# A change to a kernel

A Trainium2 kernel in raw Bass. Each change is traced through the code before it is run; then its result is given, and at the end why.

## The inputs

From the reference program:

~~~python
kernel_name = 'mk_adaln_attn_ffn_d1_seqx_r4_7d7228'
~~~

The reference program's inputs, by name, type and shape:

~~~text
x: float32 [4, 512, 256]
cond_512: float32 [4, 128]
L0_cond_down_project: float32 [256, 64]
L0_cond_down_gamma: float32 [128, 64]
L0_cond_down_beta: float32 [128, 64]
L0_cond_up_project: float32 [64, 256]
L0_cond_up_gamma: float32 [128, 256]
L0_cond_up_beta: float32 [128, 256]
L0_attn_Wp: float32 [256, 40]
L0_attn_bp: float32 [40]
L0_attn_Wv: float32 [256, 256]
L0_attn_Wo: float32 [256, 256]
L0_cond2_W_dec: float32 [128, 7710]
L0_cond2_b_dec: float32 [7710]
L0_cond2_V: float32 [30, 256]
L0_ffn_gate_w: float32 [8, 256]
L0_ffn_expert_w: float32 [8, 256, 256]
~~~

## The kernel

This version passes the check below.

~~~python
from contextlib import ExitStack
import concourse.bass as bass
from concourse import mybir
F32 = mybir.dt.float32
ALU = mybir.AluOpType
ACT = mybir.ActivationFunctionType
AX_X = mybir.AxisListType.X
P = 128
B, T, D = 4, 512, 256
TT = T // P
DC = D // P
HD = 64
H, DEPTH = 8, 5
DH = D // H
NF = 2 ** DEPTH
HG = 4
NG = H // HG
K = 30
KP = 32
E = 8
CW = 2 * P
U_COLS = D * K // 4
U_PIECE = U_COLS // 4
ROWS = 2 * CW
WARM = 8
PAIRS = [(g, 0, ((0, 0, 256), (1, 128, 128)), True, True, True) for g in range(NG)]
for _g in range(NG):
    PAIRS += [(_g, 1, ((0, 256, 256), (1, 256, 256)), False, True, False),
              (_g, 1, ((2, 256, 256), (3, 384, 128)), True, False, True)]
BP = len(PAIRS)
ALL = B * BP
BC = 2 * NG
def pair(p):
    return p // BP, PAIRS[p % BP]
def chunk(p):
    return sum(pair(i)[1][5] for i in range(p))
def width(p):
    return sum(n for _, _, n in pair(p)[1][2])
def masks(p):
    return sum(pair(i)[1][3] for i in range(p + 1))
def opening(p):
    return pair(p)[1][1] == 1 and pair(p)[1][4]
def adds(p):
    return sum(opening(i) for i in range(p + 1))
ALL_T, FIRST, SECOND = (0, 1, 2, 3), (0, 1), (2, 3)
def part(b, ts):
    return 1 if ts == FIRST else b + 2
def features(b, ts):
    return [("bias", b, ts), ("tanh", b, ts), ("feat", b, ts)]
PROLOGUE = [("gdn", (0,)), ("gup", 0), ("down", 0), ("gdn", (1, 2, 3)), ("up", 0, 0), ("up", 0, 1), ("gup", 1),
            ("VL", 0, 0), ("VL", 0, 1), *features(0, FIRST), ("VL", 0, 2), ("VL", 0, 3), ("bias", 0, SECOND),
            ("phi", 0, 0, FIRST), ("phi", 0, 1, FIRST), ("tanh", 0, SECOND), ("scores", 0), ("feat", 0, SECOND),
            ("down", 1)]
EARLY_BANK = {("gdn", (0,)): 0, ("gup", 0): 1, ("down", 0): 2, ("gdn", (1, 2, 3)): 3, ("up", 0, 0): 4, ("up", 0, 1): 5,
              ("gup", 1): 0, ("VL", 0, 0): 1, ("VL", 0, 1): 2, ("VL", 0, 2): 4, ("VL", 0, 3): 5,
              ("phi", 0, 0, FIRST): 1, ("phi", 0, 1, FIRST): 2}
def after_scores(b):
    n1, prv = b + 1, b - 1
    gaps = [[] for _ in range(BP)]
    if n1 < B:
        gaps[0] += [("up", n1, 0), ("up", n1, 1)]
        gaps[4] += [("phi", n1, 0, ALL_T), ("phi", n1, 1, ALL_T)]
    if b == 0:
        gaps[0] = [("phi", b, 0, SECOND), ("phi", b, 1, SECOND)] + gaps[0]
        gaps[1] += [("U", 0)]
        gaps[2] += [("VL", n1, 2), ("VL", n1, 3)] + features(n1, ALL_T)
        gaps[3] += [("U", 2)]
        gaps[5] += [("gup", 3), ("Uadd",)]
    elif n1 < B:
        gaps[1] += [("zs", prv, ALL_T), ("zo", prv, 0), ("zo", prv, 1), ("VL", n1, 0), ("VL", n1, 1)]
        gaps[2] += [("VL", n1, 2), ("VL", n1, 3)]
    else:
        gaps[1] += [("zs", prv, ALL_T), ("zo", prv, 0), ("zo", prv, 1)]
        gaps[4] += [("zs", b, FIRST), ("zo", b, 0)]
    if prv >= 0:
        gaps[3] += [("zoT", prv, 0), ("zoT", prv, 1)]
    return gaps
def after_context(b):
    n1, n2, prv = b + 1, b + 2, b - 1
    gaps = [[] for _ in range(BP)]
    if b == 0:
        gaps[0] += [("gup", n2)]
        gaps[1] += [("VL", n1, 0), ("VL", n1, 1)]
        gaps[2] += [("U", 1)]
        gaps[3] += [("Q",), ("U", 3)]
        gaps[4] += [("G", 0), ("ubT",)]
        gaps[5] += [("G", 1), ("down", n2), ("WoU",)]
    else:
        gaps[0] += [("zT", prv, ALL_T)]
        gaps[3] += [("out", prv, 0)]
        gaps[4] += [("out", prv, 1)]
        gaps[5] += [("out", prv, 2)]
    if b >= 1 and n1 < B:
        gaps[2] += features(n1, ALL_T)
    if prv >= 1:
        gaps[1] += [("out", prv - 1, 3)]
    if b >= 1 and n2 < B:
        gaps[5] += [("down", n2)]
    if b == B - 1:
        gaps[2] += [("zT", b, FIRST)]
        gaps[5] = [("zoT", b, 0), ("out", prv, 2), ("out", prv, 3)]
    return gaps
ORDER = list(PROLOGUE)
for _b in range(B):
    for _i, (_a, _c) in enumerate(zip(after_scores(_b), after_context(_b))):
        _p = _b * BP + _i
        if _p + 1 < ALL:
            ORDER += [("scores", _p + 1)]
        ORDER += _a + [("context", _p)]
        ORDER += _c
        if _p + 1 < ALL and opening(_p + 1):
            ORDER += [("add", _p + 1)]
ORDER += [("zT", B - 1, SECOND), ("out", B - 1, 0), ("zs", B - 1, SECOND), ("zo", B - 1, 1),
          ("out", B - 1, 1), ("zoT", B - 1, 1), ("out", B - 1, 2), ("out", B - 1, 3)]
NO_BANK = ("scores", "context", "add", "bias", "tanh", "feat", "Uadd", "zo")
EARLY = 6
WORK, _turns, _late = {}, [0] * EARLY, 0
for _n, _s in enumerate(s for s in ORDER if s[0] not in NO_BANK):
    if _s in EARLY_BANK:
        _k = EARLY_BANK[_s]
    else:
        _k, _late = 1 - _late % 2, _late + 1
    WORK[_s] = (_n, _k, _turns[_k])
    _turns[_k] += 1
EARLY_TURNS = [sum(k == i for k in EARLY_BANK.values()) for i in range(EARLY)]
def build(nc, x_tr, first, lift, vl, mix, bp, W_dec, b_dec, expert_tr, out_tr):
    with ExitStack() as ctx:
        def sb(name, shape, dt=F32):
            return ctx.enter_context(nc.sbuf_tensor(name, shape, dt))
        def ps(name, shape, dt=F32):
            return ctx.enter_context(nc.psum_tensor(name, shape, dt))
        def sem(name):
            return ctx.enter_context(nc.semaphore(name))
        first_sb = sb("first_sb", [P, KP + 2 * HD + DC * HD])
        cond_c = first_sb[:, 0:KP]
        gam_dn = first_sb[:, KP:KP + 2 * HD]
        dproj = first_sb[:, KP + 2 * HD:].rearrange("p (c h) -> p c h", c=DC)
        lift_sb = sb("lift_sb", [P, 3 * D])
        gam_up = lift_sb[:, 0:2 * D]
        uproj = lift_sb[:, 2 * D:3 * D]
        w_vl = sb("w_vl", [P, DC, D + H * DEPTH])
        mix_sb = sb("mix_sb", [P, 2 * DC * D + D + DC * P + DC * E])
        wo = mix_sb[:, 0:DC * D].rearrange("p (c n) -> p c n", c=DC)
        wo_t = mix_sb[:, DC * D:2 * DC * D].rearrange("p (c n) -> p c n", c=DC)
        v4 = mix_sb[:, 2 * DC * D:2 * DC * D + D]
        wt = mix_sb[:, 2 * DC * D + D:]
        bp_b = sb("bp_b", [P, H * DEPTH])
        wdec = sb("wdec", [P, (D + 1) * K])
        bdec = sb("bdec", [P, DC, K])
        bdec_row = sb("bdec_row", [B, K])
        ex_t = sb("ex_t", [P, E, DC, D])
        ident = sb("ident", [P, P])
        level = sb("level", [P, HG, NF])
        level_d = sb("level_d", [P, HG * NF])
        rootc = sb("rootc", [P, 1])
        ones = sb("ones", [P, DH])
        rank8 = sb("rank8", [P, TT, E])
        cond_b = sb("cond_b", [P, B, P])
        w_dn = sb("w_dn", [P, B, DC, HD])
        w_up = sb("w_up", [P, B, D])
        u_row = sb("u_row", [P, U_COLS + K])
        u_raw = sb("u_raw", [P, DC, B, K])
        u_w = sb("u_w", [P, DC, B, KP])
        ub_row = sb("ub_row", [B, TT, KP])
        ub_col = sb("ub_col", [P, B])
        wo_u = sb("wo_u", [P, DC, B * KP])
        q_bd = sb("q_bd", [P, TT, E])
        tiles = sb("tiles", [P, 2, HG, CW])
        gexp = sb("gexp", [P, 2, D])
        x_t = sb("x_t", [P, B, DC, T])
        act_t = sb("act_t", [P, T // 2])
        h_t = sb("h_t", [P, DC, T])
        v_sb = sb("v_sb", [P, 2, TT, D + H * DEPTH])
        logit = sb("logit", [P, TT, H * DEPTH])
        sign = sb("sign", [P, TT * H, DEPTH])
        feat = sb("feat", [P, TT * H, NF])
        phi_t = sb("phi_t", [P, 2, NG, T])
        prob = sb("prob", [P, 2, HG, ROWS])
        rden = sb("rden", [P, CW])
        ctx_t = sb("ctx_t", [P, 2, NG, T])
        z_t = sb("z_t", [P, P])
        z_nat = sb("z_nat", [P, TT, KP])
        smax = sb("smax", [P, TT])
        kmax = sb("kmax", [P, TT])
        hit = sb("hit", [P, TT, E])
        key = sb("key", [P, TT, E])
        pick = sb("pick", [P, TT, E])
        zo = sb("zo", [P, TT, E, KP])
        zo_t = sb("zo_t", [P, 2, T])
        u_dram = nc.dram_tensor("u_scratch", (B, D * K), F32, kind="Internal").ap()
        s_ps = ps("s_ps", [P, HG, ROWS])
        c_ps = [ps(f"c_ps{i}", [P, 2 * CW]) for i in range(2)]
        work = [ps(f"work{i}", [P, T]) for i in range(2)]
        work += [s_ps[:, h, :] for h in range(HG)]
        ld_first, ld_lift, ld_vl, ld_bp, ld_mix, ld_wdec, ld_bdec, ld_ex = [
            sem("ld_" + n) for n in ("first", "lift", "vl", "bp", "mix", "wdec", "bdec", "ex")]
        ld_x = [sem(f"ld_x{b}") for b in range(B)]
        ident_ready = sem("ident_ready")
        consts = sem("consts")
        wide_ready = sem("wide_ready")
        rootc_ready = sem("rootc_ready")
        filled = sem("filled")
        emptied = [sem(f"emptied{i}") for i in range(EARLY)]
        logit_ready = sem("logit_ready")
        sign_ready = sem("sign_ready")
        feat_ready = sem("feat_ready")
        scored = sem("scored")
        exped = sem("exped")
        masked = sem("masked")
        summed = sem("summed")
        added = sem("added")
        ctx_ready = sem("ctx_ready")
        u_stored = sem("u_stored")
        u_moved = sem("u_moved")
        u_ready = sem("u_ready")
        zo_ready = sem("zo_ready")
        chain_v = sem("chain_v")
        chain_p = sem("chain_p")
        stored = sem("stored")
        def full(eng, step):
            eng.wait_ge(filled, WORK[step][0] + 1)
        def done(eng, step):
            eng.wait_ge(emptied[WORK[step][1]], WORK[step][2] + 1)
        def bank(step):
            return work[WORK[step][1]]
        def empty(step):
            return emptied[WORK[step][1]]
        block = ctx.enter_context(nc.Block())
        @block.sync
        def _(sp):
            sp.dma_start(first_sb[:], first).then_inc(ld_first, 16)
            sp.dma_start(x_t[:, 0, 0], x_tr[0, 0:P]).then_inc(ld_x[0], 16)
            sp.dma_start(w_vl[:], vl.rearrange("p (c n) -> p c n", c=DC)).then_inc(ld_vl, 16)
            sp.dma_start(wdec[0:P // 2], W_dec[0:P // 2]).then_inc(ld_wdec, 16)
            sp.dma_start(mix_sb[:], mix).then_inc(ld_mix, 16)
            sp.dma_start(x_t[:, 2], x_tr[2].rearrange("(c p) t -> p c t", p=P)).then_inc(ld_x[2], 16)
            for s in ORDER:
                if s == ("U", 3):
                    done(sp, s)
                    for j in range(4):
                        sp.dma_start(u_dram[:, U_COLS * j:U_COLS * (j + 1)], u_row[KP * j:KP * j + B, 0:U_COLS]
                                     ).then_inc(u_stored, 16)
                    sp.wait_ge(u_stored, 16 * 4)
                    for c in range(DC):
                        sp.dma_start(u_raw[:, c], u_dram[:, P * K * c:P * K * (c + 1)].rearrange(
                            "b (p k) -> p b k", k=K)).then_inc(u_moved, 16)
                elif s[0] == "out":
                    _, b, i = s
                    c, half = i % DC, slice(CW * (i // DC), CW * (i // DC + 1))
                    done(sp, s)
                    sp.dma_start(out_tr[b, P * c:P * (c + 1), half], x_t[:, b, c, half]).then_inc(stored, 16)
            sp.wait_ge(stored, 16 * TT * B)
        @block.gpsimd
        def _(pool):
            nc.gpsimd.memset(ident[:], 0.0).then_inc(chain_p, 1)
            pool.wait_ge(chain_p, 1)
            nc.gpsimd.affine_select(out=ident[:], in_=ident[:], compare_op=ALU.not_equal, fill=1.0, base=0,
                                    pattern=[[-1, P]], channel_multiplier=1).then_inc(ident_ready, 1)
            for m in range(DEPTH + 1):
                lo, hi = (0, 1) if m == 0 else (2 ** (m - 1), 2 ** m)
                c = (2.0 ** (1 - max(m, 1)) - 2.0 ** -DEPTH) / DEPTH
                nc.gpsimd.memset(level[:, :, lo:hi], c ** 0.5)
            for e in range(E):
                nc.gpsimd.memset(rank8[:, :, e:e + 1], float(E - e))
            nc.gpsimd.memset(feat[:, :, 0:1], 1.0)
            nc.gpsimd.memset(ones[:], 1.0)
            nc.gpsimd.memset(q_bd[:], 0.0)
            nc.gpsimd.memset(u_w[:], 0.0)
            nc.gpsimd.memset(ub_row[:], 0.0).then_inc(consts, 1)
            pool.dma_start(bp_b[:], bp.rearrange("(a n) -> a n", a=1).broadcast_to([P, H * DEPTH])
                           ).then_inc(ld_bp, 16)
            pool.dma_start(bdec[:], b_dec[0:D * K].rearrange("(c p k) -> p c k", p=P, k=K)).then_inc(ld_bdec, 16)
            pool.dma_start(bdec_row[:], b_dec[D * K:].rearrange("(a k) -> a k", a=1).broadcast_to([B, K])
                           ).then_inc(ld_bdec, 16)
            for s in ORDER:
                if s[0] == "scores" and pair(s[1])[1][3]:
                    p = s[1]
                    pool.wait_ge(exped, p + 1)
                    tri = prob[:, p % 2].rearrange("p h (s q) -> p h s q", s=2)[:, :, :, 0:P]
                    nc.gpsimd.affine_select(out=tri, in_=tri, compare_op=ALU.is_ge, fill=0.0, base=0,
                                            pattern=[[0, HG], [0, 2], [1, P]], channel_multiplier=-1
                                            ).then_inc(masked, 1)
                elif s[0] == "zo" and s[1] < B - 1:
                    _, b, hf = s
                    done(pool, ("zs", b, ALL_T))
                    for t in (2 * hf, 2 * hf + 1):
                        ins = nc.gpsimd.tensor_tensor(zo[:, t], z_nat[:, t:t + 1, :].broadcast_to([P, E, KP]),
                                                      pick[:, t, :].unsqueeze(2).broadcast_to([P, E, KP]), ALU.mult)
                    ins.then_inc(zo_ready, 1)
        @block.scalar
        def _(act):
            act.dma_start(x_t[:, 0, 1], x_tr[0, P:2 * P]).then_inc(ld_x[0], 16)
            act.dma_start(lift_sb[:], lift).then_inc(ld_lift, 16)
            act.dma_start(x_t[:, 1], x_tr[1].rearrange("(c p) t -> p c t", p=P)).then_inc(ld_x[1], 16)
            act.dma_start(wdec[P // 2:P], W_dec[P // 2:P]).then_inc(ld_wdec, 16)
            act.dma_start(ex_t[:], expert_tr.rearrange("e (c p) f -> p e c f", p=P)).then_inc(ld_ex, 16)
            act.dma_start(x_t[:, 3], x_tr[3].rearrange("(c p) t -> p c t", p=P)).then_inc(ld_x[3], 16)
            for s in ORDER:
                if s[0] == "scores":
                    p = s[1]
                    act.wait_ge(scored, p + 1)
                    if p >= 2:
                        act.wait_ge(summed, p - 1)
                        if opening(p - 2):
                            act.wait_ge(added, adds(p - 2))
                    nc.scalar.activation(prob[:, p % 2, :, 0:width(p)], s_ps[:, :, 0:width(p)], ACT.Exp
                                         ).then_inc(exped, 1)
                elif s[0] == "down":
                    full(act, s)
                    nc.scalar.activation(act_t[:], bank(s)[:, 0:T // 2], ACT.Relu).then_inc(empty(s), 1)
                elif s[0] == "VL":
                    _, b, t = s
                    full(act, s)
                    nc.scalar.copy(v_sb[:, b % 2, t, :], bank(s)[:, 0:D + H * DEPTH]).then_inc(empty(s), 1)
                elif s[0] == "tanh":
                    _, b, ts = s
                    act.wait_ge(logit_ready, part(b, ts))
                    if b >= 1:
                        act.wait_ge(feat_ready, part(b, ts) - 1)
                    nc.scalar.activation(sign[:, H * ts[0]:H * (ts[-1] + 1)],
                                         logit[:, ts[0]:ts[-1] + 1].rearrange("p t (h l) -> p (t h) l", l=DEPTH),
                                         ACT.Tanh, scale=0.5).then_inc(sign_ready, 1)
                elif s[0] == "phi" and s[2] == 0:
                    _, b, g, ts = s
                    tok = slice(P * ts[0], P * (ts[-1] + 1))
                    if b == 0:
                        act.wait_ge(rootc_ready, 1)
                    full(act, s)
                    nc.scalar.activation(phi_t[:, b % 2, g, tok], bank(s)[:, tok], ACT.Copy, scale=rootc[:]
                                         ).then_inc(empty(s), 1)
                elif s[0] == "zT":
                    _, b, ts = s
                    rows = slice(KP * ts[0], KP * (ts[-1] + 1))
                    if b == 0:
                        done(act, ("ubT",))
                    full(act, s)
                    nc.scalar.activation(z_t[rows, :], bank(s)[rows, 0:P], ACT.Identity, bias=ub_col[rows, b:b + 1]
                                         ).then_inc(empty(s), 1)
                elif s[0] == "zoT":
                    full(act, s)
                    nc.scalar.copy(zo_t[:, :, CW * s[2]:CW * (s[2] + 1)], bank(s)[:].rearrange("p (e t) -> p e t", e=2)
                                   ).then_inc(empty(s), 1)
        @block.vector
        def _(dve):
            links = [0]
            def link(ins):
                links[0] += 1
                ins.then_inc(chain_v, 1)
                dve.wait_ge(chain_v, links[0])
            def normalise(m):
                b, g, half = m // BC, m % NG, m % BC // NG
                if m >= 1:
                    dve.wait_ge(ctx_ready, m)
                link(nc.vector.reciprocal(rden[:], c_ps[m % 2][:, CW:2 * CW]))
                nc.vector.tensor_tensor(ctx_t[:, b % 2, g, CW * half:CW * (half + 1)], c_ps[m % 2][:, 0:CW], rden[:],
                                        ALU.mult).then_inc(ctx_ready, 1)
            dve.wait_ge(ld_first, 16)
            nc.vector.tensor_copy(cond_b[:], cond_c[:, 0:B].unsqueeze(2).broadcast_to([P, B, P])).then_inc(wide_ready, 1)
            dve.wait_ge(consts, 1)
            dve.wait_ge(ident_ready, 1)
            link(nc.vector.tensor_tensor(level_d[:], level[:].rearrange("p h f -> p (h f)"), ident[:], ALU.mult))
            nc.vector.reduce_sum(rootc[:], level_d[:], AX_X).then_inc(rootc_ready, 1)
            for s in ORDER:
                kind = s[0]
                if kind == "gdn":
                    g = bank(s)[:].rearrange("p (b n) -> p b n", b=B)
                    full(dve, s)
                    bs, n = slice(s[1][0], s[1][-1] + 1), len(s[1])
                    link(nc.vector.tensor_tensor(w_dn[:, bs], dproj[:].unsqueeze(1).broadcast_to([P, n, DC, HD]),
                                                 g[:, bs, 0:HD].unsqueeze(2).broadcast_to([P, n, DC, HD]), ALU.mult))
                    nc.vector.tensor_tensor(w_dn[:, bs], w_dn[:, bs],
                                            g[:, bs, HD:2 * HD].unsqueeze(2).broadcast_to([P, n, DC, HD]), ALU.add
                                            ).then_inc(empty(s), 1)
                elif kind == "gup":
                    b = s[1]
                    dve.wait_ge(ld_lift, 16)
                    full(dve, s)
                    link(nc.vector.tensor_tensor(w_up[:, b, :], uproj[:], bank(s)[:, 0:D], ALU.mult))
                    nc.vector.tensor_tensor(w_up[:, b, :], w_up[:, b, :], bank(s)[:, D:2 * D], ALU.add
                                            ).then_inc(empty(s), 1)
                elif kind == "up":
                    _, b, j = s
                    full(dve, s)
                    half = slice(T // 2 * j, T // 2 * (j + 1))
                    nc.vector.tensor_tensor(h_t[:, :, half], bank(s)[:].rearrange("p (c t) -> p c t", c=DC),
                                            x_t[:, b, :, half], ALU.add).then_inc(empty(s), 1)
                elif kind == "bias":
                    _, b, ts = s
                    span = slice(ts[0], ts[-1] + 1)
                    if ts == FIRST:
                        dve.wait_ge(ld_bp, 16)
                    if b >= 1:
                        dve.wait_ge(sign_ready, part(b, ts) - 1)
                    done(dve, ("VL", b, ts[-1]))
                    nc.vector.tensor_tensor(logit[:, span], v_sb[:, b % 2, span, D:],
                                            bp_b[:].unsqueeze(1).broadcast_to([P, len(ts), H * DEPTH]), ALU.add
                                            ).then_inc(logit_ready, 1)
                elif kind == "phi" and s[2] == 1:
                    _, b, g, ts = s
                    tok = slice(P * ts[0], P * (ts[-1] + 1))
                    full(dve, s)
                    nc.vector.tensor_scalar(phi_t[:, b % 2, g, tok], bank(s)[:, tok], rootc[:], None, op0=ALU.mult
                                            ).then_inc(empty(s), 1)
                elif kind == "Q":
                    full(dve, s)
                    for j in range(TT):
                        ins = nc.vector.tensor_copy(q_bd[KP * j:KP * j + KP, j, :], bank(s)[KP * j:KP * j + KP, 0:E])
                    ins.then_inc(empty(s), 1)
                elif kind == "U":
                    m = s[1]
                    if m == 3:
                        dve.wait_ge(ld_bdec, 32)
                        full(dve, s)
                        nc.vector.tensor_tensor(ub_row[:, :, 0:K],
                                                bank(s)[0:B, U_PIECE:U_PIECE + K].unsqueeze(1).broadcast_to([B, TT, K]),
                                                bdec_row[:].unsqueeze(1).broadcast_to([B, TT, K]), ALU.add)
                    full(dve, s)
                    nc.vector.tensor_copy(u_row[:, U_PIECE * m:U_PIECE * (m + 1)], bank(s)[:, 0:U_PIECE]
                                          ).then_inc(empty(s), 1)
                elif kind == "ubT":
                    full(dve, s)
                    nc.vector.tensor_copy(ub_col[:], bank(s)[:, 0:B]).then_inc(empty(s), 1)
                elif kind == "Uadd":
                    dve.wait_ge(u_moved, 16 * DC)
                    for c in range(DC):
                        ins = nc.vector.tensor_tensor(u_w[:, c, :, 0:K], u_raw[:, c],
                                                      bdec[:, c:c + 1, :].broadcast_to([P, B, K]), ALU.add)
                    ins.then_inc(u_ready, 1)
                elif kind == "WoU":
                    full(dve, s)
                    nc.vector.tensor_copy(wo_u[:].rearrange("p c n -> p (c n)"), bank(s)[:, 0:DC * P]
                                          ).then_inc(empty(s), 1)
                elif kind == "G":
                    full(dve, s)
                    nc.vector.tensor_tensor(gexp[:, s[1], :], bank(s)[:, 0:D], v4[:], ALU.add
                                            ).then_inc(empty(s), 1)
                elif kind == "context":
                    p = s[1]
                    if pair(p)[1][5]:
                        dve.wait_ge(summed, p + 1)
                        normalise(chunk(p))
                elif kind == "add":
                    p = s[1]
                    both = prob[:, p % 2].rearrange("p h (s q) -> p h s q", s=2)
                    dve.wait_ge(exped, p + 1)
                    nc.vector.tensor_tensor(tiles[:, chunk(p) % 2], both[:, :, 0, :], both[:, :, 1, :], ALU.add
                                            ).then_inc(added, 1)
                elif kind == "zs":
                    _, b, ts = s
                    nt = len(ts)
                    span = slice(ts[0], ts[-1] + 1)
                    sc = bank(s)[:, P:P + nt * E].rearrange("p (t e) -> p t e", e=E)
                    full(dve, s)
                    if b >= 1:
                        dve.wait_ge(zo_ready, 2 * b)
                    nc.vector.tensor_copy(z_nat[:, span, :].rearrange("p t k -> p (t k)"), bank(s)[:, 0:KP * nt])
                    link(nc.vector.reduce_max(smax[:, span], sc, AX_X))
                    link(nc.vector.tensor_tensor(hit[:, span], sc,
                                                 smax[:, span].unsqueeze(2).broadcast_to([P, nt, E]), ALU.is_ge))
                    link(nc.vector.tensor_tensor(key[:, span], hit[:, span], rank8[:, span], ALU.mult))
                    link(nc.vector.reduce_max(kmax[:, span], key[:, span], AX_X))
                    nc.vector.tensor_tensor(pick[:, span], key[:, span],
                                            kmax[:, span].unsqueeze(2).broadcast_to([P, nt, E]),
                                            ALU.is_equal).then_inc(empty(s), 1)
                elif kind == "zo" and s[1] == B - 1:
                    _, b, hf = s
                    done(dve, ("zs", b, SECOND if hf else FIRST))
                    for t in (2 * hf, 2 * hf + 1):
                        ins = nc.vector.tensor_tensor(zo[:, t], z_nat[:, t:t + 1, :].broadcast_to([P, E, KP]),
                                                      pick[:, t, :].unsqueeze(2).broadcast_to([P, E, KP]), ALU.mult)
                    ins.then_inc(zo_ready, 1)
                elif kind == "out":
                    _, b, i = s
                    full(dve, s)
                    c, half = i % DC, slice(CW * (i // DC), CW * (i // DC + 1))
                    nc.vector.tensor_tensor(x_t[:, b, c, half], bank(s)[:, 0:CW], x_t[:, b, c, half], ALU.add
                                            ).then_inc(empty(s), 1)
                elif kind == "feat":
                    _, b, ts = s
                    rows = slice(H * ts[0], H * (ts[-1] + 1))
                    dve.wait_ge(sign_ready, part(b, ts))
                    if b >= 1:
                        full(dve, ("phi", b - 1, NG - 1, SECOND if b == 1 else ALL_T))
                    link(nc.vector.tensor_copy(feat[:, rows, 1:2], sign[:, rows, 0:1]))
                    for i in range(1, DEPTH):
                        n = 2 ** i
                        ins = nc.vector.tensor_tensor(feat[:, rows, n:2 * n], feat[:, rows, 0:n],
                                                      sign[:, rows, i:i + 1].broadcast_to([P, H * len(ts), n]),
                                                      ALU.mult)
                        if i < DEPTH - 1:
                            link(ins)
                    ins.then_inc(feat_ready, 1)
        @block.tensor
        def _(pe):
            def mm(o, w, r, start=True, stop=True):
                return nc.tensor.matmul(o, w, r, start=start, stop=stop, skip_group_check=True)
            def tiled(o, w, r, start, stop):
                for j in range(P // DH):
                    part = slice(DH * j, DH * (j + 1))
                    ins = mm(o[part], w[:, part], r, start=start, stop=stop)
                return ins
            def scores(p):
                b, (g, _, units, _, first, _) = pair(p)
                if p == 0:
                    for k in range(2, EARLY):
                        pe.wait_ge(emptied[k], EARLY_TURNS[k])
                else:
                    pe.wait_ge(exped, p)
                if p % BP < NG:
                    done(pe, ("phi", b, g, ALL_T if b else FIRST))
                elif b == 0 and first:
                    done(pe, ("phi", b, g, SECOND))
                for i, (kt, q0, n) in enumerate(units):
                    for h in range(HG):
                        rows = slice(NF * h, NF * (h + 1))
                        ins = mm(s_ps[:, h, CW * i:CW * i + n], phi_t[rows, b % 2, g, P * kt:P * (kt + 1)],
                                 phi_t[rows, b % 2, g, q0:q0 + n])
                ins.then_inc(scored, 1)
            def context(p):
                b, (g, half, units, diagonal, first, last) = pair(p)
                m = chunk(p)
                pe.wait_ge(exped, p + 1)
                if diagonal:
                    pe.wait_ge(masked, masks(p))
                if first and m >= 2:
                    pe.wait_ge(ctx_ready, m - 1)
                if p % BP == 0:
                    done(pe, ("VL", b, TT - 1))
                if half and last:
                    pe.wait_ge(added, adds(p))
                    for h in range(HG):
                        mm(c_ps[m % 2][DH * h:DH * (h + 1), CW:2 * CW], ones[:], tiles[:, m % 2, h, :],
                           start=False, stop=False)
                for i, (kt, q0, n) in enumerate(units):
                    lo = q0 % CW
                    for h in range(HG):
                        ins = mm(c_ps[m % 2][DH * h:DH * (h + 1), lo:lo + n],
                                 v_sb[:, b % 2, kt, DH * (HG * g + h):DH * (HG * g + h + 1)],
                                 prob[:, p % 2, h, CW * i:CW * i + n], start=(kt == 0), stop=(last and i == 1))
                    if half and first:
                        continue
                    for h in range(HG):
                        ins = mm(c_ps[m % 2][DH * h:DH * (h + 1), CW + lo:CW + lo + n], ones[:],
                                 prob[:, p % 2, h, CW * i:CW * i + n], start=False, stop=(last and i == 1))
                ins.then_inc(summed, 1)
            pe.wait_ge(ident_ready, 1)
            for _ in range(WARM):
                mm(c_ps[0][:, 0:P], ident[:], ident[:])
            for s in ORDER:
                kind = s[0]
                if kind == "scores":
                    scores(s[1])
                    continue
                if kind == "context":
                    if s[1] == 0:
                        pe.wait_ge(consts, 1)
                    context(s[1])
                    continue
                if kind in NO_BANK:
                    continue
                _, k, turn = WORK[s]
                o = bank(s)
                if turn:
                    pe.wait_ge(emptied[k], turn)
                if kind == "gdn":
                    pe.wait_ge(wide_ready, 1)
                    for b in s[1]:
                        ins = mm(o[:, P * b:P * (b + 1)], cond_b[:, b, :], gam_dn[:])
                elif kind == "gup":
                    if s[1] == 0:
                        pe.wait_ge(ld_lift, 16)
                    ins = mm(o[:], cond_b[:, s[1], :], gam_up[:])
                elif kind == "down":
                    b = s[1]
                    if b <= 1:
                        done(pe, ("gdn", (0,) if b == 0 else (1, 2, 3)))
                    pe.wait_ge(ld_x[b], 16 if b else 32)
                    for c in range(DC):
                        for j in range(4):
                            ins = mm(o[DH * j:DH * (j + 1), 0:T // 2], w_dn[:, b, c, DH * (j % 2):DH * (j % 2 + 1)],
                                     x_t[:, b, c, T // 2 * (j // 2):T // 2 * (j // 2 + 1)],
                                     start=(c == 0), stop=(c == DC - 1))
                elif kind == "up":
                    _, b, j = s
                    if j == 0:
                        done(pe, ("gup", b))
                        done(pe, ("down", b))
                    for c in range(DC):
                        ins = mm(o[:, T // 2 * c:T // 2 * (c + 1)], w_up[HD * j:HD * (j + 1), b, P * c:P * (c + 1)],
                                 act_t[HD * j:HD * (j + 1), :])
                elif kind == "VL":
                    _, b, t = s
                    if t == 0:
                        if b == 0:
                            pe.wait_ge(ld_vl, 16)
                        done(pe, ("up", b, 0))
                        done(pe, ("up", b, 1))
                    for c in range(DC):
                        ins = tiled(o[:, 0:D + H * DEPTH], h_t[:, c, P * t:P * (t + 1)], w_vl[:, c, :],
                                    start=(c == 0), stop=(c == DC - 1))
                elif kind == "phi":
                    _, b, g, ts = s
                    pe.wait_ge(feat_ready, part(b, ts))
                    for t in ts:
                        ins = nc.tensor.transpose(
                            o[:, P * t:P * (t + 1)],
                            feat[:, H * t + HG * g:H * t + HG * (g + 1), :].rearrange("p h f -> p (h f)"), ident[:])
                elif kind == "Q":
                    pe.wait_ge(ld_mix, 16)
                    for c in range(DC):
                        ins = mm(o[:, 0:E], wt[:, P * c:P * (c + 1)], wt[:, DC * P + E * c:DC * P + E * (c + 1)],
                                 start=(c == 0), stop=(c == DC - 1))
                elif kind == "U":
                    m = s[1]
                    if m == 0:
                        pe.wait_ge(ld_wdec, 32)
                    for j in range(4):
                        lo = U_COLS * j + U_PIECE * m
                        ins = mm(o[KP * j:KP * (j + 1), 0:U_PIECE], cond_c[:], wdec[:, lo:lo + U_PIECE])
                    if m == 3:
                        ins = mm(o[0:KP, U_PIECE:U_PIECE + K], cond_c[:], wdec[:, D * K:(D + 1) * K])
                elif kind == "ubT":
                    done(pe, ("U", 3))
                    ins = nc.tensor.transpose(o[:, 0:B], ub_row[:].rearrange("b j k -> b (j k)"), ident[0:B, 0:B])
                elif kind == "WoU":
                    pe.wait_ge(u_ready, 1)
                    pe.wait_ge(ld_mix, 16)
                    for c in range(DC):
                        for d in range(DC):
                            ins = tiled(o[:, P * c:P * (c + 1)], wo_t[:, d, P * c:P * (c + 1)],
                                        u_w[:, d].rearrange("p b k -> p (b k)"), start=(d == 0), stop=(d == DC - 1))
                elif kind == "G":
                    pe.wait_ge(ld_mix, 16)
                    pe.wait_ge(ld_ex, 16)
                    for hc in range(DC):
                        for j in range(4):
                            ins = mm(o[KP * j:KP * (j + 1), 0:D], wt[:, P * hc:P * hc + KP],
                                     ex_t[:, 4 * s[1] + j, hc, :], start=(hc == 0), stop=(hc == DC - 1))
                elif kind == "zT":
                    _, b, ts = s
                    if b == 0:
                        done(pe, ("ubT",))
                        done(pe, ("WoU",))
                    pe.wait_ge(ctx_ready, BC * b + (NG if ts == FIRST else BC))
                    for c in range(2 * DC):
                        for t in ts:
                            tok = slice(P * t, P * (t + 1))
                            w = u_w[:, c, b, :] if c < DC else wo_u[:, c - DC, KP * b:KP * (b + 1)]
                            r = x_t[:, b, c, tok] if c < DC else ctx_t[:, b % 2, c - DC, tok]
                            ins = mm(o[KP * t:KP * (t + 1), 0:P], w, r, start=(c == 0), stop=(c == 2 * DC - 1))
                elif kind == "zs":
                    _, b, ts = s
                    done(pe, ("zT", b, ts))
                    if b == 0:
                        done(pe, ("Q",))
                    rows = slice(KP * ts[0], KP * (ts[-1] + 1))
                    nc.tensor.transpose(o[:, 0:KP * len(ts)], z_t[rows, :], ident[rows, rows])
                    ins = mm(o[:, P:P + len(ts) * E], z_t[rows, :],
                             q_bd[rows, ts[0]:ts[-1] + 1].rearrange("p t e -> p (t e)"))
                elif kind == "zoT":
                    _, b, hf = s
                    pe.wait_ge(zo_ready, 2 * b + hf + 1)
                    for e in range(2):
                        for i in range(2):
                            ins = nc.tensor.transpose(
                                o[:, CW * e + P * i:CW * e + P * (i + 1)],
                                zo[:, 2 * hf + i, 4 * e:4 * e + 4, :].rearrange("p e k -> p (e k)"), ident[:])
                elif kind == "out":
                    _, b, i = s
                    if b == 0 and i == 0:
                        done(pe, ("G", 0))
                        done(pe, ("G", 1))
                    row, half = slice(P * (i % DC), P * (i % DC + 1)), slice(CW * (i // DC), CW * (i // DC + 1))
                    for c in range(2 * DC):
                        if c == DC:
                            done(pe, ("zoT", b, i // DC))
                        w = wo[:, c, row] if c < DC else gexp[:, c - DC, row]
                        r = ctx_t[:, b % 2, c, half] if c < DC else zo_t[:, c - DC, half]
                        ins = tiled(o[:, 0:CW], w, r, start=(c == 0), stop=(c == 2 * DC - 1))
                ins.then_inc(filled, 1)
def kernel(**inputs):
    import numpy as np
    import concourse.bacc as bacc
    from concourse.bass_utils import run_bass_kernel_spmd as run
    def halves(a):
        return np.concatenate([a[P * c:P * (c + 1)] for c in range(DC)], axis=1)
    def padded(a, rows):
        return np.concatenate([a, np.zeros((rows - a.shape[0], a.shape[1]), a.dtype)], axis=0)
    a = {n.removeprefix("L0_"): np.asarray(v) for n, v in inputs.items()}
    v4 = np.concatenate([padded(a["cond2_V"], KP)] * 4, axis=0)
    given = {
        "x_tr": a["x"].transpose(0, 2, 1),
        "first": np.concatenate([padded(a["cond_512"], KP).T, a["cond_down_gamma"], a["cond_down_beta"],
                                 halves(a["cond_down_project"])], axis=1),
        "lift": np.concatenate([a["cond_up_gamma"], a["cond_up_beta"],
                                np.concatenate([a["cond_up_project"]] * 2, axis=0)], axis=1),
        "vl": halves(np.concatenate([a["attn_Wv"], a["attn_Wp"]], axis=1)),
        "mix": np.concatenate([halves(a["attn_Wo"]), halves(a["attn_Wo"].T), v4, halves(v4.T),
                               halves(a["ffn_gate_w"].T)], axis=1),
        "bp": a["attn_bp"],
        "W_dec": a["cond2_W_dec"],
        "b_dec": a["cond2_b_dec"],
        "expert_tr": a["ffn_expert_w"].transpose(0, 2, 1),
    }
    nc = bacc.Bacc("TRN2", target_bir_lowering=False, num_devices=1)
    arrays, args = {}, []
    for name, laid in given.items():
        arrays["in_" + name] = np.ascontiguousarray(laid)
        args.append(nc.dram_tensor("in_" + name, laid.shape, mybir.dt.from_np(laid.dtype), kind="ExternalInput").ap())
    args.append(nc.dram_tensor("out_x", (B, D, T), F32, kind="ExternalOutput").ap())
    build(nc, *args)
    out = run(nc, [arrays], core_ids=[0]).results[0]["out_x"]
    return np.ascontiguousarray(out.transpose(0, 2, 1))
~~~

## The check

Each version is built for the chip and then run in the instruction-level simulator with its race detector on. The run must end, and the outputs must be finite and agree with the reference within bounds. A version can fail by a data race, a semaphore race, a deadlock, NaN or inf, wrong values, a read of memory that it has not written, or a refusal by the build. The simulator fills memory that was never written with NaN and refuses most reads of bytes that still belong to an earlier tile.

## Change 1, to the kernel above

~~~diff
--- before.py
+++ after.py
@@ -38,10 +38,14 @@
     return sum(n for _, _, n in pair(p)[1][2])
 def masks(p):
     return sum(pair(i)[1][3] for i in range(p + 1))
-def opening(p):
-    return pair(p)[1][1] == 1 and pair(p)[1][4]
+def adding(p):
+    return pair(p)[1][1] == 1 and p < ALL - 1
 def adds(p):
-    return sum(opening(i) for i in range(p + 1))
+    return sum((1 if pair(i)[1][4] else 2) for i in range(p + 1) if adding(i))
+def closes(p):
+    return pair(p)[1][1] == 1 and pair(p)[1][5] and p < ALL - 1
+def closings(p):
+    return sum(closes(i) for i in range(p + 1))
 ALL_T, FIRST, SECOND = (0, 1, 2, 3), (0, 1), (2, 3)
 def part(b, ts):
     return 1 if ts == FIRST else b + 2
@@ -67,13 +71,13 @@
         gaps[3] += [("U", 2)]
         gaps[5] += [("gup", 3), ("Uadd",)]
     elif n1 < B:
-        gaps[1] += [("zs", prv, ALL_T), ("zo", prv, 0), ("zo", prv, 1), ("VL", n1, 0), ("VL", n1, 1)]
-        gaps[2] += [("VL", n1, 2), ("VL", n1, 3)]
+        gaps[1] += [("VL", n1, 0), ("VL", n1, 1)]
+        gaps[2] += [("zs", prv, ALL_T), ("zo", prv, 0), ("zo", prv, 1), ("VL", n1, 2), ("VL", n1, 3)]
     else:
-        gaps[1] += [("zs", prv, ALL_T), ("zo", prv, 0), ("zo", prv, 1)]
+        gaps[2] += [("zs", prv, ALL_T), ("zo", prv, 0), ("zo", prv, 1)]
         gaps[4] += [("zs", b, FIRST), ("zo", b, 0)]
-    if prv >= 0:
-        gaps[3] += [("zoT", prv, 0), ("zoT", prv, 1)]
+    if prv >= 0 and n1 < B:
+        gaps[5] += [("out", prv, 1)]
     return gaps
 def after_context(b):
     n1, n2, prv = b + 1, b + 2, b - 1
@@ -86,19 +90,19 @@
         gaps[4] += [("G", 0), ("ubT",)]
         gaps[5] += [("G", 1), ("down", n2), ("WoU",)]
     else:
-        gaps[0] += [("zT", prv, ALL_T)]
-        gaps[3] += [("out", prv, 0)]
-        gaps[4] += [("out", prv, 1)]
+        gaps[1] += [("zT", prv, ALL_T)]
+        gaps[3] += [("zoT", prv, 0), ("zoT", prv, 1)]
+        gaps[4] += [("out", prv, 0)]
         gaps[5] += [("out", prv, 2)]
     if b >= 1 and n1 < B:
         gaps[2] += features(n1, ALL_T)
     if prv >= 1:
-        gaps[1] += [("out", prv - 1, 3)]
+        gaps[0] += [("out", prv - 1, 3)]
     if b >= 1 and n2 < B:
         gaps[5] += [("down", n2)]
     if b == B - 1:
         gaps[2] += [("zT", b, FIRST)]
-        gaps[5] = [("zoT", b, 0), ("out", prv, 2), ("out", prv, 3)]
+        gaps[5] = [("zoT", b, 0), ("out", prv, 1), ("out", prv, 2), ("out", prv, 3)]
     return gaps
 ORDER = list(PROLOGUE)
 for _b in range(B):
@@ -107,12 +111,14 @@
         if _p + 1 < ALL:
             ORDER += [("scores", _p + 1)]
         ORDER += _a + [("context", _p)]
+        if _p and closes(_p - 1):
+            ORDER += [("den", _p - 1)]
         ORDER += _c
-        if _p + 1 < ALL and opening(_p + 1):
+        if _p + 1 < ALL and adding(_p + 1):
             ORDER += [("add", _p + 1)]
 ORDER += [("zT", B - 1, SECOND), ("out", B - 1, 0), ("zs", B - 1, SECOND), ("zo", B - 1, 1),
           ("out", B - 1, 1), ("zoT", B - 1, 1), ("out", B - 1, 2), ("out", B - 1, 3)]
-NO_BANK = ("scores", "context", "add", "bias", "tanh", "feat", "Uadd", "zo")
+NO_BANK = ("scores", "context", "den", "add", "bias", "tanh", "feat", "Uadd", "zo")
 EARLY = 6
 WORK, _turns, _late = {}, [0] * EARLY, 0
 for _n, _s in enumerate(s for s in ORDER if s[0] not in NO_BANK):
@@ -209,6 +215,7 @@
         masked = sem("masked")
         summed = sem("summed")
         added = sem("added")
+        closed = sem("closed")
         ctx_ready = sem("ctx_ready")
         u_stored = sem("u_stored")
         u_moved = sem("u_moved")
@@ -301,7 +308,7 @@
                     act.wait_ge(scored, p + 1)
                     if p >= 2:
                         act.wait_ge(summed, p - 1)
-                        if opening(p - 2):
+                        if adding(p - 2):
                             act.wait_ge(added, adds(p - 2))
                     nc.scalar.activation(prob[:, p % 2, :, 0:width(p)], s_ps[:, :, 0:width(p)], ACT.Exp
                                          ).then_inc(exped, 1)
@@ -436,15 +443,26 @@
                                             ).then_inc(empty(s), 1)
                 elif kind == "context":
                     p = s[1]
-                    if pair(p)[1][5]:
+                    if pair(p)[1][5] and not closes(p):
                         dve.wait_ge(summed, p + 1)
                         normalise(chunk(p))
+                elif kind == "den":
+                    dve.wait_ge(closed, closings(s[1]))
+                    normalise(chunk(s[1]))
                 elif kind == "add":
                     p = s[1]
                     both = prob[:, p % 2].rearrange("p h (s q) -> p h s q", s=2)
-                    dve.wait_ge(exped, p + 1)
-                    nc.vector.tensor_tensor(tiles[:, chunk(p) % 2], both[:, :, 0, :], both[:, :, 1, :], ALU.add
-                                            ).then_inc(added, 1)
+                    acc = tiles[:, chunk(p) % 2]
+                    if pair(p)[1][4]:
+                        dve.wait_ge(exped, p + 1)
+                        nc.vector.tensor_tensor(acc, both[:, :, 0, :], both[:, :, 1, :], ALU.add).then_inc(added, 1)
+                    else:
+                        dve.wait_ge(masked, masks(p))
+                        dve.wait_ge(added, adds(p) - 2)
+                        nc.vector.tensor_tensor(acc, acc, both[:, :, 0, :], ALU.add).then_inc(added, 1)
+                        dve.wait_ge(added, adds(p) - 1)
+                        nc.vector.tensor_tensor(acc[:, :, P:CW], acc[:, :, P:CW], both[:, :, 1, 0:P], ALU.add
+                                                ).then_inc(added, 1)
                 elif kind == "zs":
                     _, b, ts = s
                     nt = len(ts)
@@ -516,6 +534,13 @@
                         ins = mm(s_ps[:, h, CW * i:CW * i + n], phi_t[rows, b % 2, g, P * kt:P * (kt + 1)],
                                  phi_t[rows, b % 2, g, q0:q0 + n])
                 ins.then_inc(scored, 1)
+            def denominators(p):
+                m = chunk(p)
+                pe.wait_ge(added, adds(p))
+                for h in range(HG):
+                    ins = mm(c_ps[m % 2][DH * h:DH * (h + 1), CW:2 * CW], ones[:], tiles[:, m % 2, h, :],
+                             start=False, stop=(p < ALL - 1))
+                return ins
             def context(p):
                 b, (g, half, units, diagonal, first, last) = pair(p)
                 m = chunk(p)
@@ -526,18 +551,15 @@
                     pe.wait_ge(ctx_ready, m - 1)
                 if p % BP == 0:
                     done(pe, ("VL", b, TT - 1))
-                if half and last:
-                    pe.wait_ge(added, adds(p))
-                    for h in range(HG):
-                        mm(c_ps[m % 2][DH * h:DH * (h + 1), CW:2 * CW], ones[:], tiles[:, m % 2, h, :],
-                           start=False, stop=False)
+                if p == ALL - 1:
+                    denominators(p)
                 for i, (kt, q0, n) in enumerate(units):
                     lo = q0 % CW
                     for h in range(HG):
                         ins = mm(c_ps[m % 2][DH * h:DH * (h + 1), lo:lo + n],
                                  v_sb[:, b % 2, kt, DH * (HG * g + h):DH * (HG * g + h + 1)],
                                  prob[:, p % 2, h, CW * i:CW * i + n], start=(kt == 0), stop=(last and i == 1))
-                    if half and first:
+                    if half and p < ALL - 1:
                         continue
                     for h in range(HG):
                         ins = mm(c_ps[m % 2][DH * h:DH * (h + 1), CW + lo:CW + lo + n], ones[:],
@@ -555,6 +577,9 @@
                     if s[1] == 0:
                         pe.wait_ge(consts, 1)
                     context(s[1])
+                    continue
+                if kind == "den":
+                    denominators(s[1]).then_inc(closed, 1)
                     continue
                 if kind in NO_BANK:
                     continue
~~~

### Trace

1. The hunks, in order.
 - Helpers: `opening` becomes `adding` (half 1, p < ALL-1). `adds` counts 1 for an opening pair and 2 for a closing one. `closes` and `closings` are new.
 - `after_scores` and `after_context`: for b >= 1, `zs`, `zo`, `zT`, `zoT` and `out` move between gaps. The two work banks in `WORK` are dealt out from this order.
 - `ORDER`: `("den", p-1)` is placed after `("context", p)`. `add` is emitted for closing pairs too. `NO_BANK` gains `den`.
 - New semaphore `closed`.
 - Scalar: the `added` wait before Exp now covers closing pairs.
 - Vector: `normalise` of closing pairs moves from `context` to `den`. `add` gets an accumulating form on `tiles`.
 - Tensor: `denominators(p)` writes c_ps[m % 2], columns CW:2*CW. `context` skips its own denominators for half-1 pairs with p < ALL-1. The `den` branch increments `closed`.

2. Constants. NG = 2, so PAIRS has 6 entries, BP = 6 and ALL = 24. Entries 0 and 1 are half 0, first and last. Entries 2 and 4 are half 1, first only. Entries 3 and 5 are half 1, last only. `chunk` for p = 0..7 is 0, 1, 2, 2, 3, 3, 4, 5. `adds` for p = 2, 3, 4, 5 is 1, 3, 4, 6. `closes` holds at 3, 5, 9, 11, 15, 17 and 21. `closings(3)` = 1 and `closings(5)` = 2.

3. Does the new in-place add cover the right queries? Pair 3 has units (2,256,256) and (3,384,128). Its prob columns 0:256 are kt 2 and columns 256:384 are kt 3, for queries 384 to 511. `acc + both[:, :, 0, :]` takes all 256 queries of kt 2, and `acc[:, :, P:CW] + both[:, :, 1, 0:P]` places kt 3 on the last 128. The width is 384, so columns 256:384 were written by Exp. The mask covers the first 128 columns of each half, and `dve.wait_ge(masked, masks(p))` with masks(3) = 3 orders the read behind it. The values are right.

4. Are the same-engine dependencies inside `add` ordered? For p = 3, `added >= adds(p) - 2` = 1 waits for the opening add, and `added >= 2` waits for the first accumulating add. Both adds are VectorE fp32 in SBUF, with every operand starting at partition 0. This closes.

5. Can Exp overwrite prob while an add still reads it? Exp 4 waits for `summed >= 3` and `added >= 1`. Exp 5 waits for `summed >= 4` and `added >= 3`. Exp 6 waits for `added >= 4`, and Exp 7 for `added >= 6`. In `ORDER`, add 5 follows context 4 while Exp 7 stands in the gap of p = 6, so the counts are reachable. This closes.

6. Do the denominators accumulate correctly? In context 2 the kt 0 matmul has `start=True` per 32-partition quadrant. On the PSUM page, the Trainium skill states that such a matmul clears the bits of the whole 2 KiB bank on the quadrants written. c_ps is 512 fp32, one bank. No other denominator matmul of chunk 2 runs, so `denominators(3)` with `start=False` finds clear bits and overwrites all 256 columns. At p = 23 the old form remains: `denominators(23)` waits for adds(23) = 22, uses the tile from add 22, and context 23 adds its own two units on top. This closes.

7. `closed` is incremented by the last matmul of `denominators(p)`, which follows context p on the PE. The TensorE page of the Trainium skill says matmuls complete in program order, so the numerators are in place too. The Vector wait `closed >= closings(p)` is exact.

8. Does the postponed `normalise` keep the chunk order? The lines are `if m >= 1: dve.wait_ge(ctx_ready, m)` and, at the end, `.then_inc(ctx_ready, 1)`. The wait therefore demands that chunks 0..m-1 have all been normalised. Vector trips by hand:
 - context 0: m = 0, no wait, ctx_ready becomes 1.
 - context 1: m = 1, wait 1, ctx_ready becomes 2.
 - context 2: not last, nothing. context 3: closes(3), skipped.
 - context 4: not last. Then den 3: `closed >= 1`, m = 2, wait 2, ctx_ready becomes 3.
 - context 5: closes(5), skipped.
 
 Next comes the batch boundary at p = 6.

9. At _p = 6 the order is `("scores", 7)`, the gap items, `("context", 6)`, then `if _p and closes(_p - 1)` gives `("den", 5)`. On the Vector queue context 6 comes first. Pair 6 is entry 0 of batch 1: last is True, half is 0, so `closes(6)` is False and the branch `if pair(p)[1][5] and not closes(p)` is taken. It waits for `summed >= 7`, then calls `normalise(chunk(6))` = normalise(4), which waits for `ctx_ready >= 4`.

10. Can anything else raise ctx_ready from 3 to 4? The only increment is the one inside `normalise`, on the Vector engine. Chunk 3's call is `normalise(chunk(5))` in `den` 5, which sits behind the wait on the same queue. The engine waits for an increment that only its own later instruction makes. This is a deadlock on every schedule.

11. Does another fault stop the run before this point? Batch 0's gaps are unchanged, apart from `den` and the additional adds. PE den 3 waits for `added >= 3`, supplied by add 3 after context 2. Context 4 needs `ctx_ready >= 2` and context 6 needs `ctx_ready >= 3`, both met. add 4 writes tiles[1] while tiles[0] is read by den 3, so they are disjoint. Normalise(2) reads c_ps[0] while the PE works on c_ps[1] in context 5; context 6 then writes c_ps[0] only after `ctx_ready >= 3`. No race appears.

12. What follows the stall? PE finishes context 6 and den 5, raising `closed` to 2, which the Vector engine never reaches. Context 7 has m = 5 and waits for `ctx_ready >= 4`, so the PE stops there at the latest. The scalar and gpsimd engines run dry behind it, and the stores of `out` never become due. The moves of `zT`, `zs` and `out` in later gaps are not reached.

13. Weighing: the arithmetic, accumulation bits and buffer reuse hold as far as execution gets. The certain fault is the ordering of normalise(4) before normalise(3) at the first batch boundary, with the chain wait on `ctx_ready` at 3 of 4. The forecast is a deadlock.

Verdict before the run: it deadlocks (chance of passing: 2 in 100).

### Result

The version deadlocked.

~~~text
DeadlockException: Deadlock detected!
simulate(): machine quiescent with 55 timeline(s) still parked — deadlock:
  core 0 I-1220: parked on SemWait { wait: SyncWait { sync_type: semaphore, id: 132, ant_name: Some("ctx_ready"), wait_mode: sem_ge_imm, wait_value: Some(4), wait_reg: None }, receive_overhead_ns: 29 }
  core 0 I-141: parked on SemWait { wait: SyncWait { sync_type: semaphore, id: 127, ant_name: Some("exped"), wait_mode: sem_ge_imm, wait_value: Some(10), wait_reg: None }, receive_overhead_ns: 35 }
[cut]
~~~

## Trying a fix

Step 10 found it: the message's `ctx_ready` wait for 4 matches `normalise(4)` queued before `den` 5. `den` must precede `context` at batch starts. Another misplaced item: in the last batch `("out", prv, 1)` follows `("zoT", b, 0)`, which replaces the `zo_t` half it reads.

~~~diff
--- before.py
+++ after.py
@@ -103,5 +103,5 @@
     if b == B - 1:
         gaps[2] += [("zT", b, FIRST)]
-        gaps[5] = [("zoT", b, 0), ("out", prv, 1), ("out", prv, 2), ("out", prv, 3)]
+        gaps[5] = [("out", prv, 1), ("zoT", b, 0), ("out", prv, 2), ("out", prv, 3)]
     return gaps
 ORDER = list(PROLOGUE)
@@ -111,7 +111,7 @@
         if _p + 1 < ALL:
             ORDER += [("scores", _p + 1)]
-        ORDER += _a + [("context", _p)]
-        if _p and closes(_p - 1):
-            ORDER += [("den", _p - 1)]
+        _x = [("context", _p)]
+        _d = [("den", _p - 1)] if _p and closes(_p - 1) else []
+        ORDER += _a + (_d + _x if _p % BP == 0 else _x + _d)
         ORDER += _c
         if _p + 1 < ALL and adding(_p + 1):
~~~

At p = 6, 12 and 18 Vector now normalises the closing chunk before the next one, so `ctx_ready` counts in order. The PE's earlier `den` needs only adds already queued before it. `out` (2, 1) reads `zo_t` before batch 3 replaces that half; `WORK` recomputes the banks. The remaining risk is another fault in the moved `zT`, `zs` and `out` steps, which the first run may not have reached; the buffer lifetimes recounted there hold. Chance of passing: 90 in 100.

The patched version passed the check.

The run confirms that the patched order ends with right values, in the simulator only, since no chip ran it. It cures the stall. At p = 6, 12 and 18 it gives up placing the first `context` of a batch between the closing add and its `den`; the closing pairs inside a batch keep that place. The `gaps[5]` hunk was not tested alone, so the run does not prove that it was needed.

## Why change 1 failed

The rule comes from the code: `normalise(m)` first runs `dve.wait_ge(ctx_ready, m)`, and its own last instruction alone raises `ctx_ready`, so chunks go in rising order on the Vector queue. Before the change each was normalised at its own `context`, in that order. A chip would hang too.

The second rule is that `zo_t` has one copy per half, so batch 3 may replace a half only after the last `out` of batch 2 has read it. Before the change `("out", prv, 1)` stood in `gaps[4]`, ahead of `("zoT", b, 0)`.

The trace in hindsight. The forecast was right. Steps 9 and 10 decided it. The result settles that nothing stopped the run earlier, as step 11 held, and the `exped` wait of 10 agrees with step 12: Exp 8 can finish and Pool then waits for Exp 9.

Step 12 left the later moves unread, and one of them held a second fault. In the last batch of the failing version no wait orders the Scalar copy of `("zoT", b, 0)` before or behind the PE's read in `("out", prv, 1)`, so that read could meet batch 3 data. The first run did not get that far, and the patched version already had the two items in the safe order, so no run showed this fault; it rests on the code.

To carry over. When a step that waits on a chained counter is postponed to a later place in a shared order list, list every call on that engine across the batch boundary and check that the counter's steps still come in rising order. Then read the moves behind the first stall as well, and check for each buffer, or each copy of one that rotates, that its last reader is still ordered before its next writer.
